# A change to a kernel

A Trainium2 kernel in raw Bass. Each change is traced through the code before it is run; then its result is given, and at the end why.

## The inputs

From the reference program:

~~~python
kernel_name = 'mk_gnn_preln_d2_gnn_r32_b66fb5'
~~~

The reference program's inputs, by name, type and shape:

~~~text
x: float32 [625, 256]
src: int32 [10625]
dst: int32 [10625]
edge_weight: float32 [10625]
L0_gnn_W0: float32 [512, 256]
L0_gnn_b0: float32 [256]
L0_gnn_W1: float32 [512, 256]
L0_gnn_b1: float32 [256]
L0_gnn_W2: float32 [512, 256]
L0_gnn_b2: float32 [256]
L0_gnn_Wf: float32 [1024, 256]
L0_gnn_bf: float32 [256]
L1_gnn_W: float32 [256, 256]
L1_gnn_bias: float32 [256]
L1_gnn_gamma: float32 [256]
L1_gnn_beta: float32 [256]
~~~

## The kernel

This version passes the check below. Parts that the changes do not touch are left out, as marked.

~~~python
from contextlib import ExitStack
import concourse.bass as bass
from concourse import mybir
F32 = mybir.dt.float32
F32R = mybir.dt.float32r
BF16 = mybir.dt.bfloat16
F16 = mybir.dt.float16
I32 = mybir.dt.int32
U8 = mybir.dt.uint8
ALU = mybir.AluOpType
ACT = mybir.ActivationFunctionType
AX = mybir.AxisListType
P = 128
NODES = 625
EDGES = 10625
D = 256
KF = D // P
LAYERS = 3
NB = 5
BLK = NODES // NB
EP = 125
TILES = EDGES // EP
PER = TILES // NB
NODES_E = NODES + 1
HALVES = ((0, 312), (312, NODES_E))
KINDS = 4
WINDOW = 28
MARGIN = 10
PRE = PER + 2
RING = 46
OH = (NB - 1) * BLK + P
SLOW = 5
STAGES = 5
LOW_AFTER = (44, 56, 74)
HEAD_AFTER = 60
EPS = 1e-5
SCALAR_TILES = (0, 6, 10)
assert EP * TILES == EDGES and PER * NB == TILES and BLK * NB == NODES
def window_base(t):
    c, j = divmod(t, PER)
    return BLK * c + 22 * (j // 3) + 7 * (j % 3) - MARGIN
def window_pieces(r):
    out = []
    for t in range(TILES):
        base = window_base(t)
        lo, hi = max(base, BLK * r), min(base + WINDOW, BLK * (r + 1))
        if lo < hi:
            out.append((t, lo - base, lo - BLK * r, hi - lo))
    return out
def last_block(t):
    return min((window_base(t) + WINDOW - 1) // BLK, NB - 1)
class Steps:
    def __init__(self, eng, sem):
        self.eng, self.sem, self.n = eng, sem, 0
    def add(self, ins):
        self.n += 1
        ins.then_inc(self.sem, 1)
        return self.n
    def wait(self, n=None):
        self.eng.wait_ge(self.sem, self.n if n is None else n)
class Groups:
    def __init__(self, filled, banks):
        self.filled, self.banks = filled, banks
        self.index, self.bank, self.read, self.earlier = {}, {}, {}, {}
        self.last = {b: None for b in range(len(banks))}
        self.turn = 0
    def plan(self, names, read, first, banks=None):
        for i, name in enumerate(names):
            b = banks[i] if banks and banks[i] is not None else self.spare[self.turn % len(self.spare)]
            self.turn += not banks or banks[i] is None
            self.index[name] = len(self.index)
            self.bank[name], self.read[name] = self.banks[b], (read, first + i)
            self.earlier[name], self.last[b] = self.last[b], name
    def wait_free(self, eng, name):
        if self.earlier[name] is not None:
            eng.wait_ge(*self.read[self.earlier[name]])
    def wait_filled(self, eng, name):
        eng.wait_ge(self.filled, self.index[name] + 1)
def gnn_kernel(nc, x, src, dst, edge_weight, W0, b0, W1, b1, W2, b2, Wf, bf, W4, b4, gamma, beta, out):
    with ExitStack() as ctx:
        def psum(name, shape, dt):
            return ctx.enter_context(nc.psum_tensor(name, shape, dt))
        def sem(name):
            return ctx.enter_context(nc.semaphore(name))
        arena_base = (nc.sbuf_base + 31) // 32 * 32
        arena_top = [0]
        def size(shape, dt):
            n = 1
            for s in shape[1:]:
                n *= s
            return (n * {F32: 4, F32R: 4, I32: 4, BF16: 2, F16: 2}[dt] + 31) // 32 * 32
        def sb(name, shape, dt):
            t = nc.alloc_sbuf_tensor_at(name, shape, dt, offset=arena_base + arena_top[0])
            arena_top[0] += size(shape, dt)
            return t
        def overlay(start, end, specs):
            made = []
            for name, shape, dt in specs:
                made.append(nc.alloc_sbuf_tensor_at(name, shape, dt, offset=arena_base + start))
                start += size(shape, dt)
            assert start <= end, (start, end)
            return made
        ident = sb("ident", [P, P], F32)
# ... lines 104 to 106 left out
        zeros_bf = sb("zeros_bf", [EP, P], BF16)
        base_id = sb("base_id", [EP, NB, 18], F32)
        flag = sb("flag", [1, 1], I32)
        edge_rows_i = sb("edge_rows_i", [TILES, 2, EP], I32)
        edge_rows = sb("edge_rows", [TILES, 3, EP], F32)
        edge_cols = sb("edge_cols", [EP, 3, TILES], F32)
        weight_rest = sb("weight_rest", [EP, 2, TILES], F32)
        weight_parts = sb("weight_parts", [EP, 3, TILES], BF16)
        parts_f = sb("parts_f", [EP, 3, TILES], F32)
# ... lines 116 to 124 left out
        x_in = sb("x_in", [BLK, NB, D], F32)
        bf_all = sb("bf_all", [BLK, D], F32)
        vec_rows = sb("vec_rows", [6 * KF, P], F32)
        vecs = sb("vecs", [P, 6 * KF], F32)
        stats = sb("stats", [P, NB, 6], F32)
        moments = sb("moments", [P, NB, 2], F32)
        rstd = sb("rstd", [P, NB], F32)
# ... lines 132 to 137 left out
        RAW = 3
        raw = [sb(f"raw{i}", [P, 2 * KF, D], F32) for i in range(RAW)]
        wd = [[sb(f"wd{l}_{s}", [P, KF, D], F32R) for s in ("hi", "lo")] for l in range(LAYERS)]
        wb = [[sb(f"wb{l}_{s}", [P, KF, D], F32R) for s in ("hi", "lo")] for l in range(LAYERS)]
        wf01 = [sb(f"wf01_{s}", [P, 2 * KF, D], F32R) for s in ("hi", "lo")]
# ... lines 143 to 166 left out
        fence = ctx.enter_context(nc.sbuf_tensor("arena", [P, arena_top[0] + 32], U8))
# ... lines 168 to 173 left out
        bias_loaded = sem("bias_loaded")
        raw_loaded = [sem(f"raw_loaded{i}") for i in range(RAW)]
        ident_ready = sem("ident_ready")
        constants_ready = sem("constants_ready")
        pool_steps = sem("pool_steps")
        vector_steps = sem("vector_steps")
        edge_rows_ready = sem("edge_rows_ready")
        edge_cols_ready = sem("edge_cols_ready")
        parts_ready = sem("parts_ready")
        window_ready = sem("window_ready")
        high_window_ready = sem("high_window_ready")
        weighted_windows_ready = sem("weighted_windows_ready")
# ... lines 186 to 196 left out
        variance_ready = sem("variance_ready")
        std_ready = sem("std_ready")
        norm_ready = sem("norm_ready")
        h0_ready = sem("h0_ready")
# ... lines 201 to 209 left out
        u_lo_ready = sem("u_lo_ready")
# ... lines 211 to 217 left out
        weights_t_lo = sem("weights_t_lo")
        vecs_ready = sem("vecs_ready")
        xb_ready = sem("xb_ready")
# ... lines 221 to 224 left out
        h4_lo_ready = sem("h4_lo_ready")
# ... lines 226 to 229 left out
        QUADS = [(f, h) for h in range(2) for f in range(KF)]
        AGG = [(f, h) for f in range(KF) for h in range(2)]
        ROWS = ((0, 4), (4, 5))
        TURNS = [[(r, s) for s in range(4)] for r in range(NB)] + [[(r, 4) for r in range(4)], [(4, 4)]]
        WT_EARLY = 7
        Y_GROUPS = [[(0, b) for b in range(4)], [(0, 4)], [(1, 0), (1, 1)], [(1, 2), (1, 3), (1, 4)]]
        groups = Groups(filled, bank)
        groups.spare = (5, 6, 7)
# ... lines 238 to 246 left out
        groups.spare, groups.turn = (4, 5, 6, 7), 0
# ... lines 248 to 252 left out
        for l in range(1, LAYERS):
            groups.plan([("u", l, b) for b in range(2)], u_lo_ready, NB * l + 1)
            if l == 1:
                groups.plan([("wt", i) for i in range(1, WT_EARLY)], weights_t_lo, 2)
            groups.plan([("u", l, b) for b in range(2, NB)], u_lo_ready, NB * l + 3)
            groups.plan([("own", l, q) for q in range(4)], own_ready, 4 * l + 1)
            groups.plan([("z", l, q) for q in range(4)], z_read, 4 * l + 1, banks=range(4))
            groups.plan([("head", l, b) for b in range(NB)], x1_added, NB * l + 1, banks=(0, 1, None, None, None))
        groups.plan([("head", LAYERS, b) for b in range(NB)], x1_added, NB * LAYERS + 1)
        groups.plan([("wt", i) for i in range(WT_EARLY, len(TURNS))], weights_t_lo, WT_EARLY + 1)
        groups.plan([("h4", b) for b in range(NB)], h4_lo_ready, 1, banks=(0, 1, 2, 3, None))
        groups.plan([("g", b) for b in range(NB)], u_lo_ready, NB * LAYERS + 1)
        groups.plan([("agg", q) for q in range(4)], y_ready, 1, banks=range(4))
        groups.plan([("y", i) for i in range(len(Y_GROUPS))], out_ready, 1)
# ... lines 267 to 274 left out
        def _(sp):
# ... lines 276 to 286 left out
            for i, pairs in enumerate(Y_GROUPS):
# ... lines 288 to 290 left out
                sp.dma_start(out[BLK * b:BLK * (b + n), P * f:P * (f + 1)].rearrange("(b p) d -> p b d", p=BLK),
                             x_in[:, b:b + n, P * f:P * (f + 1)]).then_inc(out_stored, 16)
            sp.wait_ge(out_stored, 16 * len(Y_GROUPS))
        @block.gpsimd
        def _(pool):
            step = Steps(pool, pool_steps)
            step.add(pool.memset(ident[:, :], 0.0))
            step.wait()
            pool.affine_select(out=ident[:, :], in_=ident[:, :], compare_op=ALU.not_equal, fill=1.0,
                               base=0, pattern=[[-1, P]], channel_multiplier=1).then_inc(ident_ready, 1)
            pool.iota(base_id[:, :, :].rearrange("p c (a b) -> p c a b", b=3),
                      [[BLK, NB], [22, 6], [7, 3]], base=-MARGIN, channel_multiplier=0,
                      allow_small_or_imprecise_dtypes=True).then_inc(constants_ready, 1)
            pool.iota(node_id[:, :], [[1, OH]], base=0, channel_multiplier=0,
                      allow_small_or_imprecise_dtypes=True).then_inc(constants_ready, 1)
            pool.memset(ones_f[:, :], 1.0)
            pool.memset(zeros_bf[:, :], 0.0)
            pool.memset(counts[:, :, NODES:NODES_E].bitcast(F32), 0.0)
            pool.memset(h0_hi[:, :, NODES:NODES_E].bitcast(F32), 0.0)
# ... lines 310 to 312 left out
            for k in range(3):
                step.add(pool.tensor_copy(weight_parts[:, k, :], w))
                step.wait()
                if k < 2:
                    step.add(pool.tensor_tensor(weight_rest[:, k, :], w, weight_parts[:, k, :], ALU.subtract))
                    step.wait()
                    w = weight_rest[:, k, :]
            def weighted_windows(c, first=1):
                pool.wait_ge(window_ready, c + 1)
                hot = dst_hot[:, PER * c:PER * (c + 1), :, :]
                for k in range(first, KINDS):
                    part = weight_parts[:, k - 1, PER * c:PER * (c + 1)].unsqueeze(2).to_broadcast([EP, PER, WINDOW])
                    ins = pool.tensor_tensor(hot[:, :, k, :], hot[:, :, 0, :], part, ALU.mult)
                ins.then_inc(weighted_windows_ready, 1)
            def difference(l):
                r = raw[l]
                pool.wait_ge(raw_loaded[l], 16)
                pool.tensor_tensor(r[:, 0:KF, :], r[:, 0:KF, :], r[:, KF:2 * KF, :], ALU.subtract).then_inc(w_diff, 1)
            def low_part(n_hi, lo, source, hi):
                pool.wait_ge(w_hi, n_hi)
                pool.tensor_tensor(lo, source, hi.bitcast(F32), ALU.subtract).then_inc(w_lo_pool, 1)
            def sum_weights(g):
                r, s = divmod(g, NB)
                pool.wait_ge(block_copied, g + 1)
                part = stage[:, g % STAGES, :, :]
                step.add(pool.tensor_tensor(part[:, 1, :], part[:, 1, :], part[:, 2, :], ALU.add))
                step.wait()
                pool.tensor_tensor(weights[:, s, BLK * r:BLK * (r + 1)], part[:, 0, :], part[:, 1, :],
                                   ALU.add).then_inc(weights_summed, 1)
            weighted_windows(0, first=2)
            low_part(1, wb[0][1][:, :, :], raw[0][:, KF:2 * KF, :], wb[0][0][:, :, :])
            difference(0)
            weighted_windows(1)
            low_part(2, wd[0][1][:, :, :], raw[0][:, 0:KF, :], wd[0][0][:, :, :])
            weighted_windows(2)
            difference(1)
            difference(2)
            pool.tensor_copy(parts_f[:, :, :], weight_parts[:, :, :]).then_inc(parts_ready, 1)
            for g in range(NB * NB):
                sum_weights(g)
                if g == 4:
                    weighted_windows(3)
                    pool.wait_ge(bias_loaded, 16)
                    pool.wait_ge(h0_ready, NB)
                    pool.tensor_tensor(x_in[:, :, :], x_in[:, :, :],
                                       bf_all[:, :].unsqueeze(1).to_broadcast([BLK, NB, D]), ALU.add).then_inc(xb_ready, 1)
                if g == 9:
                    weighted_windows(4)
            pool.wait_ge(block_built, NB * NB)
# ... lines 362 to 378 left out
        def _(dve):
            step = Steps(dve, vector_steps)
            dve.wait_ge(edges_loaded, 32)
            dve.tensor_copy(edge_rows[:, 0:2, :], edge_rows_i[:, :, :]).then_inc(edge_rows_ready, 1)
            stds = [0]
            def inverse_std(o, variance):
                stds[0] += 1
                dve.tensor_scalar(o, variance, EPS, None, ALU.add).then_inc(variance_ready, 1)
                dve.wait_ge(std_ready, stds[0])
                step.add(dve.reciprocal(o, o))
                step.wait()
            def moments_of(b):
                step.add(dve.bn_stats(stats[0:BLK, b, :], x_in[:, b, :]))
            def scale_shift(blocks, ready):
                for b in blocks:
                    step.wait(step.n - len(blocks) + 1 if b == blocks[0] else None)
                    last = dve.bn_aggr(moments[0:BLK, b, :], stats[0:BLK, b, :])
                step.add(last)
                step.wait()
                lo, hi = blocks[0], blocks[-1] + 1
                inverse_std(rstd[0:BLK, lo:hi], moments[0:BLK, lo:hi, 1])
                dve.scalar_tensor_tensor(out=shift[0:BLK, lo:hi], in0=moments[0:BLK, lo:hi, 0], scalar=-1.0,
                                         in1=rstd[0:BLK, lo:hi], op0=ALU.mult, op1=ALU.mult).then_inc(ready, 1)
            groups.wait_filled(dve, "edges")
            e3 = groups.bank["edges"][0:EP, 0:3 * TILES].rearrange("p (v t) -> p v t", v=3)
# ... lines 404 to 406 left out
            step.add(dve.tensor_tensor(rel[:, :, :], edge_cols[:, 1, :].rearrange("p (c j) -> p c j", c=NB),
                                       base_id[:, :, 0:PER], ALU.subtract))
            step.wait()
            dve.wait_ge(constants_ready, 3)
            def plain_window(c):
                hot = dst_hot[:, PER * c:PER * (c + 1), :, :]
                ids = node_id[:, 0:WINDOW].unsqueeze(1).to_broadcast([EP, PER, WINDOW])
                at = rel[:, c, :].unsqueeze(2).to_broadcast([EP, PER, WINDOW])
                dve.tensor_tensor(hot[:, :, 0, :], ids, at, ALU.is_equal).then_inc(window_ready, 1)
            def high_window(c):
                hot = dst_hot[:, PER * c:PER * (c + 1), :, :]
                dve.wait_ge(pool_steps, 2)
                dve.wait_ge(window_ready, c + 1)
                part = weight_parts[:, 0, PER * c:PER * (c + 1)].unsqueeze(2).to_broadcast([EP, PER, WINDOW])
                dve.tensor_tensor(hot[:, :, 1, :], hot[:, :, 0, :], part, ALU.mult).then_inc(high_window_ready, 1)
            def source_tile(t):
                if t not in SCALAR_TILES:
                    dve.tensor_scalar(src_hot[:, t % RING, :], node_id[:, :], edge_cols[:, 0, t:t + 1], None,
                                      ALU.is_equal).then_inc(src_hot_vector, 1)
# ... lines 426 to 446 left out
            def low_rows(name, b, n):
                dve.wait_ge(u_hi_ready, n)
                dve.tensor_tensor(u_lo[:, b, :], groups.bank[name][0:BLK, 0:D], u_hi[:, b, :].bitcast(F32),
                                  ALU.subtract).then_inc(u_lo_ready, 1)
# ... lines 451 to 468 left out
            def low_part(n_hi, lo, source, hi):
                dve.wait_ge(w_hi, n_hi)
                dve.tensor_tensor(lo, source, hi.bitcast(F32), ALU.subtract).then_inc(w_lo_vector, 1)
            def low_parts(i):
                if i == 0:
                    low_part(3, wf01[1][:, 0:KF, :], raw[0][:, 0:KF, :], wf01[0][:, 0:KF, :])
                if i in (1, 2):
                    low_part(2 * i + 2, wb[i][1][:, :, :], raw[i][:, KF:2 * KF, :], wb[i][0][:, :, :])
                    low_part(2 * i + 3, wd[i][1][:, :, :], raw[i][:, 0:KF, :], wd[i][0][:, :, :])
                if i == 2:
                    low_part(8, wf01[1][:, KF:2 * KF, :], raw[0][:, KF:2 * KF, :], wf01[0][:, KF:2 * KF, :])
            def count_columns(i):
                lo, hi = ROWS[i]
                groups.wait_filled(dve, ("cnt", i))
                c = groups.bank[("cnt", i)][0:BLK, 0:2 * (hi - lo)].rearrange("p (r two) -> p r two", two=2)[:, :, 0]
                step.add(dve.tensor_scalar(count_cols[:, 0, lo:hi], c, 1.0, None, ALU.max))
                step.wait()
                dve.reciprocal(count_cols[:, 0, lo:hi], count_cols[:, 0, lo:hi])
                dve.tensor_scalar(count_cols[:, 1, lo:hi], c, 1.0, None, ALU.min).then_inc(count_cols_ready, 1)
            def add_head(l, b):
                if l == 0 and b == 0:
                    dve.wait_ge(xb_ready, 1)
                groups.wait_filled(dve, ("head", l, b))
                dve.wait_ge(x1_added, NB * (l - 1) + b + 1) if l else None
                dve.tensor_tensor(x_in[:, b, :], x_in[:, b, :], groups.bank[("head", l, b)][0:BLK, 0:D],
                                  ALU.add).then_inc(x1_added, 1)
            dve.wait_ge(flag_ready, 1)
            general = dve.value_load(flag[0:1, 0:1], min_val=0, max_val=1)
            with dve.If(general > 0):
                dve.wait_ge(parts_ready, 1)
                for r in range(NB):
                    with dve.Fori(0, PER) as j:
                        for i in range(SLOW):
# ... lines 502 to 534 left out
            def turned(i, t):
                b, pairs = groups.bank[("wt", i)], TURNS[i]
                r, s = pairs[0]
                if len(pairs) == 1:
                    return b[0:BLK, 0:BLK], t[:, r, BLK * s:BLK * (s + 1)]
                if pairs[1][0] == r:
                    return b[0:BLK, 0:4 * BLK], t[:, r, BLK * s:BLK * (s + 4)]
                return b[0:BLK, 0:4 * BLK].rearrange("p (r n) -> p r n", r=4), t[:, r:r + 4, BLK * s:BLK * (s + 1)]
            def z_step(l, q):
                f, h = QUADS[q]
                a, e = HALVES[h]
                n = 4 * l + q + 1
                groups.wait_filled(dve, ("z", l, q))
                if l == 0 and f == 0:
                    dve.wait_ge(count_rows_ready, 1 if h == 0 else 3)
                    dve.wait_ge(constants_ready, 4)
                dve.tensor_tensor(pre_t[:, f, a:e], groups.bank[("z", l, q)][:, 0:e - a], inv_count[:, a:e],
                                  ALU.mult).then_inc(z_read, 1)
                dve.wait_ge(z_read, n)
                dve.wait_ge(own_masked, n)
                dve.tensor_tensor(pre_t[:, f, a:e], pre_t[:, f, a:e], own[:, f, a:e], ALU.add).then_inc(z_ready, 1)
            def h_low(l, q):
                f, h = QUADS[q]
                a, e = HALVES[h]
                dve.wait_ge(h_hi_ready, NB + 4 * l + q + 1)
                dve.scalar_tensor_tensor(out=h_lo[l + 1][:, f, a:e], in0=pre_t[:, f, a:e], scalar=0.0,
                                         in1=h_hi[l + 1][:, f, a:e].bitcast(F32), op0=ALU.max,
                                         op1=ALU.subtract).then_inc(h_lo_ready, 1)
            def turned_low(i):
                dve.wait_ge(weights_t_hi, i + 1)
                p, lo = turned(i, weights_lo)
                dve.tensor_tensor(lo, p, turned(i, weights_hi)[1].bitcast(F32), ALU.subtract).then_inc(weights_t_lo, 1)
            for l in range(LAYERS):
                if l >= 1:
# ... lines 569 to 571 left out
                                turned_low(i)
                        low_rows(("u", l, b), b, NB * l + b + 1)
                z_step(l, 0)
                z_step(l, 1)
                if l == 0:
                    count_columns(1)
                h_low(l, 0)
                h_low(l, 1)
                if l == 0:
                    turned_low(0)
# ... lines 582 to 588 left out
            for part in ((0, 1, 2), (3, 4)):
                for b in part:
                    add_head(LAYERS, b)
                for b in part:
                    dve.wait_ge(x1_added, NB * LAYERS + b + 1)
                    moments_of(b)
                scale_shift(part, norm4_ready)
            for b in range(NB):
                dve.wait_ge(h4_hi_ready, b + 1)
                t2 = groups.bank[("h4", b)][:, 0:KF * BLK].rearrange("p (f n) -> p f n", f=KF)
                cols = slice(BLK * b, BLK * (b + 1))
                dve.tensor_tensor(h4_lo[:, :, cols], t2, h4_hi[:, :, cols].bitcast(F32),
                                  ALU.subtract).then_inc(h4_lo_ready, 1)
            for b in range(NB):
                low_rows(("g", b), b, NB * LAYERS + b + 1)
            vec = lambda k, f: vecs[:, KF * k + f:KF * k + f + 1]
            for f in range(KF):
                for h, (a, e) in enumerate(HALVES):
                    q = AGG.index((f, h))
                    groups.wait_filled(dve, ("agg", q))
                    step.add(dve.bn_stats(stats[:, 2 * f + h, :], groups.bank[("agg", q)][:, 0:min(e, NODES) - a]))
                step.wait()
                step.add(dve.bn_aggr(moments[:, f, :], stats[:, 2 * f:2 * f + 2, :].rearrange("p a b -> p (a b)")))
                step.wait()
                stds[0] += 1
                dve.tensor_scalar(rstd[:, f:f + 1], moments[:, f, 1:2], EPS, None, ALU.add).then_inc(variance_ready, 1)
                step.add(dve.tensor_tensor(shift[:, f:f + 1], moments[:, f, 0:1], vec(3, f), ALU.add))
                step.wait()
                step.add(dve.tensor_tensor(shift[:, f:f + 1], vec(3, f), shift[:, f:f + 1], ALU.subtract))
                dve.wait_ge(std_ready, stds[0])
                step.add(dve.reciprocal(rstd[:, f:f + 1], rstd[:, f:f + 1]))
                step.wait()
                step.add(dve.tensor_tensor(rstd[:, f:f + 1], rstd[:, f:f + 1], vec(4, f), ALU.mult))
                step.wait()
                dve.scalar_tensor_tensor(out=shift[:, f:f + 1], in0=shift[:, f:f + 1], scalar=rstd[:, f:f + 1],
                                         in1=vec(5, f), op0=ALU.mult, op1=ALU.add).then_inc(bn_ready, 1)
            for i, pairs in enumerate(Y_GROUPS):
                f, b = pairs[0]
# ... lines 627 to 629 left out
                dve.tensor_tensor(o, o, groups.bank[("y", i)][0:BLK, 0:P * n].rearrange("p (b d) -> p b d", b=n),
                                  ALU.add).then_inc(out_ready, 1)
        @block.scalar
        def _(act):
            act.dma_start(edge_rows[:, 2, :], edge_weight.rearrange("(t p) -> t p", p=EP)).then_inc(edge_weights_loaded, 16)
            act.dma_start(x_in[:, :, :], x.rearrange("(b p) d -> p b d", p=BLK)).then_inc(x_loaded, 16)
            copy = lambda o, i: nc.scalar.activation(o, i, ACT.Copy)
            stds = [0]
            def root(o):
                stds[0] += 1
                act.wait_ge(variance_ready, stds[0])
                nc.scalar.activation(o, o, ACT.Sqrt).then_inc(std_ready, 1)
            def high_part(o, i):
                copy(o, i).then_inc(w_hi, 1)
            tiles_made = [0]
            def source_tile(t):
                if tiles_made[0]:
                    act.wait_ge(src_hot_scalar, tiles_made[0])
                tiles_made[0] += 1
                nc.scalar.activation(distance[:, :], node_id[:, :], ACT.Abs, bias=edge_cols[:, 0, t:t + 1],
                                     scale=-1.0).then_inc(distance_ready, 1)
                act.wait_ge(distance_ready, tiles_made[0])
                nc.scalar.activation(src_hot[:, t % RING, :], distance[:, :], ACT.Relu, bias=1.0,
                                     scale=-1.0).then_inc(src_hot_scalar, 1)
            def high_rows(name, b):
                groups.wait_filled(act, name)
                copy(u_hi[:, b, :], groups.bank[name][0:BLK, 0:D]).then_inc(u_hi_ready, 1)
            def own_terms(l):
                for q, (f, h) in enumerate(QUADS):
                    a, e = HALVES[h]
                    groups.wait_filled(act, ("own", l, q))
                    if l >= 1:
                        act.wait_ge(z_ready, 4 * (l - 1) + q + 1)
                    nc.scalar.activation(own[:, f, a:e], groups.bank[("own", l, q)][:, 0:e - a], ACT.Identity,
                                         bias=vecs[:, KF * l + f:KF * l + f + 1]).then_inc(own_ready, 1)
            act.wait_ge(edge_cols_ready, 1)
            act.wait_ge(constants_ready, 3)
            source_tile(0)
            act.wait_ge(raw_loaded[0], 16)
            high_part(wb[0][0][:, :, :], raw[0][:, KF:2 * KF, :])
            root(rstd[0:BLK, 0:NB])
            act.wait_ge(norm_ready, 1)
            for b in range(NB):
                nc.scalar.activation(h0[:, b, :], x_in[:, b, :], ACT.Relu, bias=shift[0:BLK, b:b + 1],
                                     scale=rstd[0:BLK, b:b + 1]).then_inc(h0_ready, 1)
            for b in range(NB):
                if b == 3:
                    source_tile(6)
                groups.wait_filled(act, ("h0", b))
                t2 = groups.bank[("h0", b)][:, 0:KF * BLK].rearrange("p (f n) -> p f n", f=KF)
                copy(h0_hi[:, :, BLK * b:BLK * (b + 1)], t2).then_inc(h_hi_ready, 1)
            source_tile(10)
            high_rows(("u", 0, 0), 0)
            act.wait_ge(w_diff, 1)
            high_part(wd[0][0][:, :, :], raw[0][:, 0:KF, :])
            for b in range(1, NB):
                high_rows(("u", 0, b), b)
            act.wait_ge(vecs_ready, 1)
            def copy_block(g):
                r, s = divmod(g, NB)
                act.wait_ge(block_built, g + 1)
                if g >= STAGES:
                    act.wait_ge(weights_summed, g - STAGES + 1)
                copy(counts[:, s, BLK * r:BLK * (r + 1)], built[g % NB][0:BLK, 0, 0:BLK])
                copy(stage[:, g % STAGES, :, :], built[g % NB][0:BLK, 1:KINDS, 0:BLK]).then_inc(block_copied, 1)
            for r in range(NB):
                for s in range(NB):
                    copy_block(NB * r + s)
                if r == 0:
                    own_terms(0)
                    act.wait_ge(raw_loaded[0], 32)
                    high_part(wf01[0][:, 0:KF, :], raw[0][:, 0:KF, :])
                    act.wait_ge(w_diff, 3)
                if r in (1, 2):
                    high_part(wb[r][0][:, :, :], raw[r][:, KF:2 * KF, :])
# ... lines 705 to 707 left out
            def count_row(k, i):
                lo, hi = ROWS[i]
                groups.wait_filled(act, ("row", k, i))
                copy((inv_count, has_edge)[k][:, BLK * lo:BLK * hi],
                     groups.bank[("row", k, i)][:, 0:BLK * (hi - lo)]).then_inc(count_rows_ready, 1)
            count_row(0, 0)
            count_row(1, 0)
            act.wait_ge(raw_loaded[1], 32)
            high_part(wf23_hi[:, :, :], raw[1][:, :, :])
            def turned(i):
                b, pairs = groups.bank[("wt", i)], TURNS[i]
                r, s = pairs[0]
                if len(pairs) == 1:
                    return b[0:BLK, 0:BLK], weights_hi[:, r, BLK * s:BLK * (s + 1)]
                if pairs[1][0] == r:
                    return b[0:BLK, 0:4 * BLK], weights_hi[:, r, BLK * s:BLK * (s + 4)]
                return (b[0:BLK, 0:4 * BLK].rearrange("p (r n) -> p r n", r=4),
                        weights_hi[:, r:r + 4, BLK * s:BLK * (s + 1)])
            def turned_high(i):
                groups.wait_filled(act, ("wt", i))
                p, hi = turned(i)
                copy(hi, p).then_inc(weights_t_hi, 1)
            for l in range(LAYERS):
# ... lines 731 to 737 left out
                for q, (f, h) in enumerate(QUADS):
                    a, e = HALVES[h]
                    if l == 0 and q == 2:
                        turned_high(0)
                        count_row(0, 1)
                        count_row(1, 1)
                    act.wait_ge(z_ready, 4 * l + q + 1)
                    nc.scalar.activation(h_hi[l + 1][:, f, a:e], pre_t[:, f, a:e], ACT.Relu).then_inc(h_hi_ready, 1)
                if l == 0:
                    act.wait_ge(raw_loaded[2], 32)
                    high_part(w4[0][:, :, :], raw[2][:, 0:KF, :])
            act.wait_ge(h_lo_ready, 4 * LAYERS)
            n = 0
            for part in ((0, 1, 2), (3, 4)):
                root(rstd[0:BLK, part[0]:part[-1] + 1])
                n += 1
                act.wait_ge(norm4_ready, n)
                for b in part:
                    nc.scalar.activation(h4_rows[:, b, :], x_in[:, b, :], ACT.Relu, bias=shift[0:BLK, b:b + 1],
                                         scale=rstd[0:BLK, b:b + 1]).then_inc(h4_rows_ready, 1)
            for b in range(NB):
                groups.wait_filled(act, ("h4", b))
                t2 = groups.bank[("h4", b)][:, 0:KF * BLK].rearrange("p (f n) -> p f n", f=KF)
                copy(h4_hi[:, :, BLK * b:BLK * (b + 1)], t2).then_inc(h4_hi_ready, 1)
            for b in range(NB):
                high_rows(("g", b), b)
            for f in range(KF):
                root(rstd[:, f:f + 1])
                act.wait_ge(bn_ready, f + 1)
                for h, (a, e) in enumerate(HALVES):
                    e = min(e, NODES)
                    q = AGG.index((f, h))
                    nc.scalar.activation(pre_t[:, f, a:e], groups.bank[("agg", q)][:, 0:e - a], ACT.Relu,
                                         bias=shift[:, f:f + 1], scale=rstd[:, f:f + 1]).then_inc(y_ready, 1)
        @block.tensor
        def _(pe):
            def three(o, lhs, rhs, start, stop):
                (lh, ll), (rh, rl) = lhs, rhs
                pe.matmul(o, lh, rh, start=start, stop=False)
                pe.matmul(o, ll, rh, start=False, stop=False)
                return pe.matmul(o, lh, rl, start=False, stop=stop)
            def fill(name):
                groups.wait_free(pe, name)
                return groups.bank[name]
            pe.wait_ge(ident_ready, 1)
            pe.wait_ge(edge_rows_ready, 1)
            pe.wait_ge(edge_weights_loaded, 16)
# ... lines 785 to 792 left out
            def turn_h0(b):
                pe.wait_ge(h0_ready, b + 1)
                o = fill(("h0", b))
                for f in range(KF):
                    ins = pe.transpose(o[:, BLK * f:BLK * (f + 1)], h0[:, b, P * f:P * (f + 1)], ident[0:BLK, 0:BLK])
                ins.then_inc(filled, 1)
            def project(name, b, lhs, rhs):
                o = fill(name)
                for k in range(len(lhs)):
                    ins = three(o[0:BLK, 0:D], lhs[k], rhs[k], k == 0, k == len(lhs) - 1)
                ins.then_inc(filled, 1)
            def feature_rows(hi, lo, b):
                return [(hi[:, k, BLK * b:BLK * (b + 1)], lo[:, k, BLK * b:BLK * (b + 1)]) for k in range(KF)]
            def neighbour_terms(l, blocks=range(NB)):
                for b in blocks:
                    if l == 0:
                        pe.wait_ge(h0_lo_ready, b + 1)
                        pe.wait_ge(*LO_WB0)
                    elif b in (0, 2):
                        pe.wait_ge(h_lo_ready, 4 * (l - 1) + (2 if b == 0 else 4))
                    project(("u", l, b), b, feature_rows(h_hi[l], h_lo[l], b),
                            [(wb[l][0][:, k, :], wb[l][1][:, k, :]) for k in range(KF)])
            def own_terms(l):
                for q, (f, h) in enumerate(QUADS):
                    a, e = HALVES[h]
                    o = fill(("own", l, q))
                    fc = slice(P * f, P * (f + 1))
                    for k in range(KF):
                        ins = three(o[:, 0:e - a], (wd[l][0][:, k, fc], wd[l][1][:, k, fc]),
                                    (h_hi[l][:, k, a:e], h_lo[l][:, k, a:e]), k == 0, k == KF - 1)
                    ins.then_inc(filled, 1)
            def head(l):
                (wh, c), (wl, _) = wf_of(l, 0), wf_of(l, 1)
                for b in range(NB):
                    if l == LAYERS and b in (0, 2):
                        pe.wait_ge(h_lo_ready, 4 * (l - 1) + (2 if b == 0 else 4))
                    project(("head", l, b), b, feature_rows(h_hi[l], h_lo[l], b),
                            [(wh[:, c + k, :], wl[:, c + k, :]) for k in range(KF)])
            def edges_into(i, r, low):
                cols = groups.bank[("cnt", i)][0:BLK, 2 * (r - ROWS[i][0]):2 * (r - ROWS[i][0]) + 2]
                parts = [counts, counts_lo] if low else [counts]
                pe.wait_ge(block_copied, NB * (r + 1))
                for part in parts:
                    for s in range(NB):
                        ins = pe.matmul(cols, part[:, s, BLK * r:BLK * (r + 1)], ones_r[:, :],
                                        start=(s == 0 and part is counts), stop=(s == NB - 1 and part is parts[-1]),
                                        skip_group_check=True)
                return ins
            def count_rows(i):
                pe.wait_ge(count_cols_ready, i + 1)
                lo, hi = ROWS[i]
                for k in range(2):
                    o = fill(("row", k, i))
                    for b in range(lo, hi):
                        ins = pe.matmul(o[:, BLK * (b - lo):BLK * (b - lo + 1)],
                                        count_cols[:, k, b:b + 1].to_broadcast([BLK, P]), ident[0:BLK, 0:BLK],
                                        start=True, stop=True)
                    ins.then_inc(filled, 1)
            def first_counts(low):
                fill(("cnt", 0))
                for r in range(*ROWS[0]):
                    ins = edges_into(0, r, low)
                ins.then_inc(filled, 1)
# ... lines 856 to 861 left out
            def between(r):
                if r == 0:
                    pe.wait_ge(*LO_WD0)
                    own_terms(0)
                if r == 1:
                    pe.wait_ge(*LO_WF0)
                    head(0)
# ... lines 869 to 901 left out
                def wait_tile(t):
                    made[t in SCALAR_TILES] += 1
                    if t in SCALAR_TILES:
                        pe.wait_ge(src_hot_scalar, made[1])
                    else:
                        pe.wait_ge(src_hot_vector, made[0])
                    if t % PER == 0:
                        pe.wait_ge(high_window_ready, 1)
                        pe.wait_ge(weighted_windows_ready, t // PER + 1)
# ... lines 911 to 913 left out
                    def place(s, i):
                        t, c0, n0, n = pieces[i]
                        return pe.matmul(built[s][:, :, n0:n0 + n], src_hot[:, t % RING, BLK * s:BLK * s + P],
                                         dst_hot[:, t, :, c0:c0 + n], start=(i == 0), stop=(i == len(pieces) - 1),
                                         skip_group_check=True)
# ... lines 919 to 967 left out
            def turn_weights(indices):
                pe.wait_ge(weights_summed, NB * NB)
                for i in indices:
                    o = fill(("wt", i))
                    for n, (r, s) in enumerate(TURNS[i]):
                        ins = pe.transpose(o[0:BLK, BLK * n:BLK * (n + 1)], weights[:, s, BLK * r:BLK * (r + 1)],
                                           ident[0:BLK, 0:BLK])
                    ins.then_inc(filled, 1)
# ... lines 976 to 995 left out
                pe.wait_ge(*(LO_WF1 if l == 1 else LO_WF23))
                head(l)
            head(LAYERS)
            for b in range(NB):
                pe.wait_ge(h4_rows_ready, b + 1)
                o = fill(("h4", b))
                for f in range(KF):
                    ins = pe.transpose(o[:, BLK * f:BLK * (f + 1)], h4_rows[:, b, P * f:P * (f + 1)], ident[0:BLK, 0:BLK])
                ins.then_inc(filled, 1)
            pe.wait_ge(*LO_W4)
            for b in range(NB):
                pe.wait_ge(h4_lo_ready, b + 1)
                project(("g", b), b, feature_rows(h4_hi, h4_lo, b), [(w4[0][:, k, :], w4[1][:, k, :]) for k in range(KF)])
            pe.wait_ge(u_lo_ready, NB * (LAYERS + 1))
            for q, (f, h) in enumerate(AGG):
                a, e = HALVES[h]
                o = fill(("agg", q))
                for k in range(NB):
                    ins = three(o[:, 0:e - a], (u_hi[:, k, P * f:P * (f + 1)], u_lo[:, k, P * f:P * (f + 1)]),
                                (weights_hi[:, k, a:e], weights_lo[:, k, a:e]), k == 0, k == NB - 1)
                ins.then_inc(filled, 1)
            for i, pairs in enumerate(Y_GROUPS):
# ... lines 1018 to 1022 left out
_INS = ['x', 'src', 'dst', 'edge_weight', 'L0_gnn_W0', 'L0_gnn_b0', 'L0_gnn_W1', 'L0_gnn_b1', 'L0_gnn_W2', 'L0_gnn_b2',
        'L0_gnn_Wf', 'L0_gnn_bf', 'L1_gnn_W', 'L1_gnn_bias', 'L1_gnn_gamma', 'L1_gnn_beta']
def kernel(**inputs):
# ... lines 1026 to 1030 left out
    for name in _INS:
        a = _np.ascontiguousarray(inputs[name])
        arrays[f"in_{name}_dram"] = a
        args.append(nc.dram_tensor(f"in_{name}_dram", a.shape, mybir.dt.from_np(a.dtype), kind="ExternalInput").ap())
    args.append(nc.dram_tensor("out_dram", (NODES, D), F32, kind="ExternalOutput").ap())
# ... lines 1036 to 1038 left out
~~~

## The check

Each version is built for the chip and then run in the instruction-level simulator with its race detector on. The run must end, and the outputs must be finite and agree with the reference within bounds. A version can fail by a data race, a semaphore race, a deadlock, NaN or inf, wrong values, a read of memory that it has not written, or a refusal by the build. The simulator fills memory that was never written with NaN and refuses most reads of bytes that still belong to an earlier tile. The race detector takes semaphore waits and drains, with what follows from them, as order. Queue order serves between TensorE's matmuls and transposes, except in the row-tile case below; on another engine it does not order a compute instruction's write after an earlier compute instruction's read, whatever the distance. It also counts as data races, when nothing orders them, two engines on one PSUM bank and 32-partition quadrant, reads included; two matmuls from different row tiles of one tiling mode into one bank and quadrant; and two Pool instructions in which different Q7 cores both read or both write the same 16 partitions, the cores being counted from each operand's start partition. A wait on an engine's compute instruction covers its earlier compute instructions. Most reads of SBUF or PSUM bytes last written under another tensor's name are refused, padding included.

## Change 1, to the kernel above

~~~diff
--- before.py
+++ after.py
@@ -31,8 +31,8 @@
 OH = (NB - 1) * BLK + P
 SLOW = 5
 STAGES = 5
-LOW_AFTER = (44, 56, 74)
-HEAD_AFTER = 60
+LOW_AFTER = (33, 53, 74)
+HEAD_AFTER = 46
 EPS = 1e-5
 SCALAR_TILES = (0, 6, 10)
 assert EP * TILES == EDGES and PER * NB == TILES and BLK * NB == NODES
@@ -107,6 +107,8 @@
         zeros_bf = sb("zeros_bf", [EP, P], BF16)
         base_id = sb("base_id", [EP, NB, 18], F32)
         flag = sb("flag", [1, 1], I32)
+        eps = sb("eps", [P, 1], F32)
+        root_table = sb("root_table", [1, 1], F32)
         edge_rows_i = sb("edge_rows_i", [TILES, 2, EP], I32)
         edge_rows = sb("edge_rows", [TILES, 3, EP], F32)
         edge_cols = sb("edge_cols", [EP, 3, TILES], F32)
@@ -179,7 +181,6 @@
         vector_steps = sem("vector_steps")
         edge_rows_ready = sem("edge_rows_ready")
         edge_cols_ready = sem("edge_cols_ready")
-        parts_ready = sem("parts_ready")
         window_ready = sem("window_ready")
         high_window_ready = sem("high_window_ready")
         weighted_windows_ready = sem("weighted_windows_ready")
@@ -231,7 +232,7 @@
         AGG = [(f, h) for f in range(KF) for h in range(2)]
         ROWS = ((0, 4), (4, 5))
         TURNS = [[(r, s) for s in range(4)] for r in range(NB)] + [[(r, 4) for r in range(4)], [(4, 4)]]
-        WT_EARLY = 7
+        WT_EARLY = 4
         Y_GROUPS = [[(0, b) for b in range(4)], [(0, 4)], [(1, 0), (1, 1)], [(1, 2), (1, 3), (1, 4)]]
         groups = Groups(filled, bank)
         groups.spare = (5, 6, 7)
@@ -253,14 +254,16 @@
         for l in range(1, LAYERS):
             groups.plan([("u", l, b) for b in range(2)], u_lo_ready, NB * l + 1)
             if l == 1:
-                groups.plan([("wt", i) for i in range(1, WT_EARLY)], weights_t_lo, 2)
+                groups.plan([("wt", i) for i in range(1, WT_EARLY)], weights_t_lo, 2, banks=(0, 1, None, None, None, None))
             groups.plan([("u", l, b) for b in range(2, NB)], u_lo_ready, NB * l + 3)
             groups.plan([("own", l, q) for q in range(4)], own_ready, 4 * l + 1)
             groups.plan([("z", l, q) for q in range(4)], z_read, 4 * l + 1, banks=range(4))
             groups.plan([("head", l, b) for b in range(NB)], x1_added, NB * l + 1, banks=(0, 1, None, None, None))
         groups.plan([("head", LAYERS, b) for b in range(NB)], x1_added, NB * LAYERS + 1)
-        groups.plan([("wt", i) for i in range(WT_EARLY, len(TURNS))], weights_t_lo, WT_EARLY + 1)
-        groups.plan([("h4", b) for b in range(NB)], h4_lo_ready, 1, banks=(0, 1, 2, 3, None))
+        groups.plan([("wt", WT_EARLY)], weights_t_lo, WT_EARLY + 1)
+        groups.plan([("h4", b) for b in range(3)], h4_lo_ready, 1, banks=(0, 1, 2))
+        groups.plan([("wt", i) for i in range(WT_EARLY + 1, len(TURNS))], weights_t_lo, WT_EARLY + 2)
+        groups.plan([("h4", b) for b in (3, 4)], h4_lo_ready, 4, banks=(3, None))
         groups.plan([("g", b) for b in range(NB)], u_lo_ready, NB * LAYERS + 1)
         groups.plan([("agg", q) for q in range(4)], y_ready, 1, banks=range(4))
         groups.plan([("y", i) for i in range(len(Y_GROUPS))], out_ready, 1)
@@ -303,6 +306,7 @@
                       allow_small_or_imprecise_dtypes=True).then_inc(constants_ready, 1)
             pool.iota(node_id[:, :], [[1, OH]], base=0, channel_multiplier=0,
                       allow_small_or_imprecise_dtypes=True).then_inc(constants_ready, 1)
+            pool.memset(eps[:, :], EPS)
             pool.memset(ones_f[:, :], 1.0)
             pool.memset(zeros_bf[:, :], 0.0)
             pool.memset(counts[:, :, NODES:NODES_E].bitcast(F32), 0.0)
@@ -343,19 +347,19 @@
             low_part(1, wb[0][1][:, :, :], raw[0][:, KF:2 * KF, :], wb[0][0][:, :, :])
             difference(0)
             weighted_windows(1)
+            pool.wait_ge(bias_loaded, 16)
+            pool.wait_ge(h0_ready, NB)
+            pool.wait_ge(norm_ready, 1)
+            pool.tensor_tensor(x_in[:, :, :], x_in[:, :, :],
+                               bf_all[:, :].unsqueeze(1).to_broadcast([BLK, NB, D]), ALU.add).then_inc(xb_ready, 1)
             low_part(2, wd[0][1][:, :, :], raw[0][:, 0:KF, :], wd[0][0][:, :, :])
             weighted_windows(2)
             difference(1)
             difference(2)
-            pool.tensor_copy(parts_f[:, :, :], weight_parts[:, :, :]).then_inc(parts_ready, 1)
             for g in range(NB * NB):
                 sum_weights(g)
                 if g == 4:
                     weighted_windows(3)
-                    pool.wait_ge(bias_loaded, 16)
-                    pool.wait_ge(h0_ready, NB)
-                    pool.tensor_tensor(x_in[:, :, :], x_in[:, :, :],
-                                       bf_all[:, :].unsqueeze(1).to_broadcast([BLK, NB, D]), ALU.add).then_inc(xb_ready, 1)
                 if g == 9:
                     weighted_windows(4)
             pool.wait_ge(block_built, NB * NB)
@@ -381,22 +385,18 @@
             dve.wait_ge(edges_loaded, 32)
             dve.tensor_copy(edge_rows[:, 0:2, :], edge_rows_i[:, :, :]).then_inc(edge_rows_ready, 1)
             stds = [0]
-            def inverse_std(o, variance):
-                stds[0] += 1
-                dve.tensor_scalar(o, variance, EPS, None, ALU.add).then_inc(variance_ready, 1)
-                dve.wait_ge(std_ready, stds[0])
-                step.add(dve.reciprocal(o, o))
-                step.wait()
             def moments_of(b):
                 step.add(dve.bn_stats(stats[0:BLK, b, :], x_in[:, b, :]))
             def scale_shift(blocks, ready):
                 for b in blocks:
                     step.wait(step.n - len(blocks) + 1 if b == blocks[0] else None)
                     last = dve.bn_aggr(moments[0:BLK, b, :], stats[0:BLK, b, :])
-                step.add(last)
+                last.then_inc(variance_ready, 1)
+                stds[0] += 1
+                dve.wait_ge(std_ready, stds[0])
+                lo, hi = blocks[0], blocks[-1] + 1
+                step.add(dve.reciprocal(rstd[0:BLK, lo:hi], rstd[0:BLK, lo:hi]))
                 step.wait()
-                lo, hi = blocks[0], blocks[-1] + 1
-                inverse_std(rstd[0:BLK, lo:hi], moments[0:BLK, lo:hi, 1])
                 dve.scalar_tensor_tensor(out=shift[0:BLK, lo:hi], in0=moments[0:BLK, lo:hi, 0], scalar=-1.0,
                                          in1=rstd[0:BLK, lo:hi], op0=ALU.mult, op1=ALU.mult).then_inc(ready, 1)
             groups.wait_filled(dve, "edges")
@@ -495,7 +495,9 @@
             dve.wait_ge(flag_ready, 1)
             general = dve.value_load(flag[0:1, 0:1], min_val=0, max_val=1)
             with dve.If(general > 0):
-                dve.wait_ge(parts_ready, 1)
+                dve.wait_ge(pool_steps, 6)
+                step.add(dve.tensor_copy(parts_f[:, :, :], weight_parts[:, :, :]))
+                step.wait()
                 for r in range(NB):
                     with dve.Fori(0, PER) as j:
                         for i in range(SLOW):
@@ -572,9 +574,9 @@
                                 turned_low(i)
                         low_rows(("u", l, b), b, NB * l + b + 1)
                 z_step(l, 0)
-                z_step(l, 1)
                 if l == 0:
                     count_columns(1)
+                z_step(l, 1)
                 h_low(l, 0)
                 h_low(l, 1)
                 if l == 0:
@@ -594,11 +596,15 @@
                     moments_of(b)
                 scale_shift(part, norm4_ready)
             for b in range(NB):
+                if b == 3:
+                    turned_low(WT_EARLY)
                 dve.wait_ge(h4_hi_ready, b + 1)
                 t2 = groups.bank[("h4", b)][:, 0:KF * BLK].rearrange("p (f n) -> p f n", f=KF)
                 cols = slice(BLK * b, BLK * (b + 1))
                 dve.tensor_tensor(h4_lo[:, :, cols], t2, h4_hi[:, :, cols].bitcast(F32),
                                   ALU.subtract).then_inc(h4_lo_ready, 1)
+            for i in range(WT_EARLY + 1, len(TURNS)):
+                turned_low(i)
             for b in range(NB):
                 low_rows(("g", b), b, NB * LAYERS + b + 1)
             vec = lambda k, f: vecs[:, KF * k + f:KF * k + f + 1]
@@ -608,10 +614,10 @@
                     groups.wait_filled(dve, ("agg", q))
                     step.add(dve.bn_stats(stats[:, 2 * f + h, :], groups.bank[("agg", q)][:, 0:min(e, NODES) - a]))
                 step.wait()
-                step.add(dve.bn_aggr(moments[:, f, :], stats[:, 2 * f:2 * f + 2, :].rearrange("p a b -> p (a b)")))
-                step.wait()
                 stds[0] += 1
-                dve.tensor_scalar(rstd[:, f:f + 1], moments[:, f, 1:2], EPS, None, ALU.add).then_inc(variance_ready, 1)
+                dve.bn_aggr(moments[:, f, :],
+                            stats[:, 2 * f:2 * f + 2, :].rearrange("p a b -> p (a b)")).then_inc(variance_ready, 1)
+                dve.wait_ge(variance_ready, stds[0])
                 step.add(dve.tensor_tensor(shift[:, f:f + 1], moments[:, f, 0:1], vec(3, f), ALU.add))
                 step.wait()
                 step.add(dve.tensor_tensor(shift[:, f:f + 1], vec(3, f), shift[:, f:f + 1], ALU.subtract))
@@ -635,10 +641,12 @@
             act.dma_start(x_in[:, :, :], x.rearrange("(b p) d -> p b d", p=BLK)).then_inc(x_loaded, 16)
             copy = lambda o, i: nc.scalar.activation(o, i, ACT.Copy)
             stds = [0]
-            def root(o):
+            act.wait_ge(ident_ready, 1)
+            nc.scalar.activation(root_table[:, :], ident[0:1, 0:1], ACT.Sqrt)
+            def root(o, variance):
                 stds[0] += 1
                 act.wait_ge(variance_ready, stds[0])
-                nc.scalar.activation(o, o, ACT.Sqrt).then_inc(std_ready, 1)
+                nc.scalar.activation(o, variance, ACT.Sqrt, bias=eps[0:o.shape[0], :]).then_inc(std_ready, 1)
             def high_part(o, i):
                 copy(o, i).then_inc(w_hi, 1)
             tiles_made = [0]
@@ -654,8 +662,9 @@
             def high_rows(name, b):
                 groups.wait_filled(act, name)
                 copy(u_hi[:, b, :], groups.bank[name][0:BLK, 0:D]).then_inc(u_hi_ready, 1)
-            def own_terms(l):
-                for q, (f, h) in enumerate(QUADS):
+            def own_terms(l, quads=range(4)):
+                for q in quads:
+                    f, h = QUADS[q]
                     a, e = HALVES[h]
                     groups.wait_filled(act, ("own", l, q))
                     if l >= 1:
@@ -667,7 +676,7 @@
             source_tile(0)
             act.wait_ge(raw_loaded[0], 16)
             high_part(wb[0][0][:, :, :], raw[0][:, KF:2 * KF, :])
-            root(rstd[0:BLK, 0:NB])
+            root(rstd[0:BLK, 0:NB], moments[0:BLK, 0:NB, 1])
             act.wait_ge(norm_ready, 1)
             for b in range(NB):
                 nc.scalar.activation(h0[:, b, :], x_in[:, b, :], ACT.Relu, bias=shift[0:BLK, b:b + 1],
@@ -695,8 +704,9 @@
             for r in range(NB):
                 for s in range(NB):
                     copy_block(NB * r + s)
+                    if r == 0 and s:
+                        own_terms(0, (s - 1,))
                 if r == 0:
-                    own_terms(0)
                     act.wait_ge(raw_loaded[0], 32)
                     high_part(wf01[0][:, 0:KF, :], raw[0][:, 0:KF, :])
                     act.wait_ge(w_diff, 3)
@@ -749,20 +759,24 @@
             act.wait_ge(h_lo_ready, 4 * LAYERS)
             n = 0
             for part in ((0, 1, 2), (3, 4)):
-                root(rstd[0:BLK, part[0]:part[-1] + 1])
+                root(rstd[0:BLK, part[0]:part[-1] + 1], moments[0:BLK, part[0]:part[-1] + 1, 1])
                 n += 1
                 act.wait_ge(norm4_ready, n)
                 for b in part:
                     nc.scalar.activation(h4_rows[:, b, :], x_in[:, b, :], ACT.Relu, bias=shift[0:BLK, b:b + 1],
                                          scale=rstd[0:BLK, b:b + 1]).then_inc(h4_rows_ready, 1)
             for b in range(NB):
+                if b == 3:
+                    turned_high(WT_EARLY)
                 groups.wait_filled(act, ("h4", b))
                 t2 = groups.bank[("h4", b)][:, 0:KF * BLK].rearrange("p (f n) -> p f n", f=KF)
                 copy(h4_hi[:, :, BLK * b:BLK * (b + 1)], t2).then_inc(h4_hi_ready, 1)
+            for i in range(WT_EARLY + 1, len(TURNS)):
+                turned_high(i)
             for b in range(NB):
                 high_rows(("g", b), b)
             for f in range(KF):
-                root(rstd[:, f:f + 1])
+                root(rstd[:, f:f + 1], moments[:, f, 1:2])
                 act.wait_ge(bn_ready, f + 1)
                 for h, (a, e) in enumerate(HALVES):
                     e = min(e, NODES)
@@ -996,7 +1010,10 @@
                 pe.wait_ge(*(LO_WF1 if l == 1 else LO_WF23))
                 head(l)
             head(LAYERS)
+            turn_weights((WT_EARLY,))
             for b in range(NB):
+                if b == 3:
+                    turn_weights(range(WT_EARLY + 1, len(TURNS)))
                 pe.wait_ge(h4_rows_ready, b + 1)
                 o = fill(("h4", b))
                 for f in range(KF):
@@ -1006,11 +1023,12 @@
             for b in range(NB):
                 pe.wait_ge(h4_lo_ready, b + 1)
                 project(("g", b), b, feature_rows(h4_hi, h4_lo, b), [(w4[0][:, k, :], w4[1][:, k, :]) for k in range(KF)])
-            pe.wait_ge(u_lo_ready, NB * (LAYERS + 1))
             for q, (f, h) in enumerate(AGG):
                 a, e = HALVES[h]
                 o = fill(("agg", q))
                 for k in range(NB):
+                    if q == 0:
+                        pe.wait_ge(u_lo_ready, NB * LAYERS + k + 1)
                     ins = three(o[:, 0:e - a], (u_hi[:, k, P * f:P * (f + 1)], u_lo[:, k, P * f:P * (f + 1)]),
                                 (weights_hi[:, k, a:e], weights_lo[:, k, a:e]), k == 0, k == NB - 1)
                 ins.then_inc(filled, 1)
~~~

### Trace

1. Hunks in diff order.
- `LOW_AFTER`, `HEAD_AFTER`: the tile counts after which DVE does low parts and heads.
- New SBUF `eps` [P,1] and `root_table` [1,1].
- `parts_ready` removed.
- `WT_EARLY` 7 to 4; `wt` 1..3 get banks 0, 1 and a spare; tail plan is wt 4, h4 0..2, wt 5..6, h4 3..4.
- Pool: memset of `eps`; bias add into `x_in` moved forward with a `norm_ready` wait; copy into `parts_f` removed.
- DVE: `inverse_std` removed, `bn_aggr` now increments `variance_ready`; `parts_f` copied inside `dve.If`; `count_columns(1)` earlier; `turned_low` among the h4 work; batch-norm steps reordered.
- ACT: early Sqrt on `ident`; `root(o, variance)` with bias `eps`; `own_terms(0)` between copies; `turned_high` in the tail.
- PE: `turn_weights` in the tail; `u_lo_ready` waited per k.

2. `LOW_AFTER`: does DVE wait at tile 33 for something that needs later tiles? `low_parts(0)` waits `w_hi` 3, which ACT raises after row 0 is copied. Row 0 uses tiles with base below 125: t=17 has base 115, t=18 has 122, t=19 has 137-10+... that is 125+7·2-10=129. So tiles to 18 suffice. For 53, `w_hi` 5 follows row 1: t=35 has base 247, t=36 is above 250. At 46, head(0) follows row 1 in `between(1)`. No cycle in the printed parts; the placing code is partly left out.

3. `eps`: who orders it before ACT reads it? The memset follows the second `constants_ready` increment, and ACT waits `constants_ready` 3 before its first `root`. The two iotas give 2; the third increment is in left-out lines (310 to 312 continue the Pool queue after `eps`). If it is there, a wait on it covers `eps`. The printed lines raise no contrary order. As an operand, the Trainium skill (ScalarE: Activation LUTs) allows a per-partition [128,1] bias pointer. `eps[0:o.shape[0], :]` gives 125 or 128 rows, matching `o`.

4. `root_table`: `act.wait_ge(ident_ready, 1)` orders the read after `affine_select`; ident[0,0] is 1.0. Nothing reads the result. Closed.

5. `scale_shift`: DVE no longer waits on its own `bn_aggr`. It waits `std_ready`, which ACT raises after waiting `variance_ready` from the last `bn_aggr`; that covers the earlier ones. DVE's later read of `moments` is ordered through ACT. ACT's new write of `rstd[0:125,0:3]` against its own h0 reads of `rstd`: h0 reads raise `h0_ready`, PE waits it, then ACT waits `filled`. Ordered.

6. Batch norm: f=0 gives `variance_ready` 4, as `stds` was 3 after the three earlier calls. DVE waits that value itself before reading the mean; ACT reads the variance column. Reads only on both sides. `rstd` reciprocal still waits `std_ready`. Closed.

7. `x_in` add on Pool: readers are DVE's `bn_stats` (covered by `norm_ready` 1) and ACT's five h0 activations (`h0_ready` 5). Pool stalls here before `low_part(2...)`; ACT's path to h0 needs `raw_loaded`, `variance_ready` and `norm_ready`, none of which needs Pool's later work in the printed lines. Closed.

8. `own_terms(0, (s - 1,))`: ACT copies g=0 and g=1, then waits for own q=0 before copying g=2. Does PE reach own terms with only two copies? Row 0 fills `built[0..4]`, five distinct banks, so no copy is needed, provided `between(0)` comes before row 1 refills them; its call is left out. Own uses spares 5, 6, 7, and q=3 waits for q=0's `own_ready`, which ACT gives. No cycle seen.

9. Tail order. `TURNS` has 5+2=7 entries, so the old tail was empty. Planned order: head3, wt4, h4 0,1,2, wt5, wt6, h4 3,4, g. PE: `turn_weights((4,))`, h4 0..2, `turn_weights(range(5, 7))`, h4 3,4. Equal. `weights_t_lo` thresholds 5, 6, 7 match DVE's `turned_low(4)`, then 5, 6. Spares rotate over four banks: wt4, wt5, wt6 follow head3 1, 2, 3, and h4_4 follows head3 4; all are freed by `x1_added`. g0..g2 follow wt4..wt6, which DVE reads before `low_rows`. Closed.

10. PE's per-k wait at `agg`: `u_lo_ready` 16 for k=0 comes from `low_rows` g0, after `turned_low(5)` and `(6)` on DVE, so all of `weights_hi` and `weights_lo` is covered. k=4 waits 20. Closed. `count_columns(1)` ahead of `z_step(0, 1)` only adds a wait on an already queued fill, as far as printed.

11. `parts_f` in the branch. The wait `pool_steps` 6: ident memset 1, then copy 2, subtract 3, copy 4, subtract 5, copy 6. All of `weight_parts` is written. Closed for data.

12. The same hunk adds `step.add(dve.tensor_copy(...))` and `step.wait()` under `with dve.If(general > 0):`. What does the count do when the branch is skipped? `Steps.add` does `self.n += 1` in Python while the kernel is built, whatever the runtime flag. The increment of `vector_steps` is attached to the `tensor_copy`, which runs only if the branch is taken. Say n = N before: inside, n = N+1, and the semaphore stays N when `general` is 0.

13. Do later waits use that n? `count_columns(1)` does `step.add(...)` making n N+2 or more, then `step.wait()`: `wait_ge(vector_steps, n)`. The semaphore can reach only one less. DVE stands there; the reciprocal, `count_cols_ready`, the count rows, z and all after never come. The removed `parts_ready` wait had no such count.

14. Which branch does the input take? The window scheme, with 17 edges per node, is the fast path, and the branch is the general fallback with `Fori` over tiles; the flag's computation is left out. With the flag at 1 the counts would agree. Could lines 502 to 534 make up the missing step? They are unseen and unchanged; the printed lines just before the `If` save no `step.n`.

15. Weighing: every other place closes on printed lines or rests on unseen ones. The step counted at build time but run only under the flag leaves DVE's next `step.wait()` after the `If` one short, on every schedule with the flag at 0. The forecast is a hang, with a pass possible only if the left-out branch code rebalances the count or the flag is set.

Verdict before the run: it deadlocks (chance of passing: 27 in 100).

### Result

The version deadlocked.

~~~text
DeadlockException: Deadlock detected!
simulate(): machine quiescent with 19 timeline(s) still parked — deadlock:
  core 0 I-1415: parked on SemWait { wait: SyncWait { sync_type: semaphore, id: 111, ant_name: Some("vector_steps"), wait_mode: sem_ge_imm, wait_value: Some(12), wait_reg: None }, receive_overhead_ns: 7 }
  core 0 I-144: parked on SemWait { wait: SyncWait { sync_type: semaphore, id: 159, ant_name: Some("out_ready"), wait_mode: sem_ge_imm, wait_value: Some(1), wait_reg: None }, receive_overhead_ns: 0 }
  core 0 I-1841: parked on SemWait { wait: SyncWait { sync_type: semaphore, id: 137, ant_name: Some("filled"), wait_mode: sem_ge_imm, wait_value: Some(24), wait_reg: None }, receive_overhead_ns: 8 }
[cut]
~~~

## Trying a fix

Steps 12 and 13 found this fault: I-1415 is parked on `vector_steps` at 12, an engine unnamed by the cut message on `filled` at 24. The branch needs its own completion semaphore, outside `Steps`; a copy before the `If` would run needlessly on the fast path.

~~~diff
--- before.py
+++ after.py
@@ -182,4 +182,5 @@
         edge_rows_ready = sem("edge_rows_ready")
         edge_cols_ready = sem("edge_cols_ready")
+        parts_ready = sem("parts_ready")
         window_ready = sem("window_ready")
         high_window_ready = sem("high_window_ready")
@@ -497,6 +498,6 @@
             with dve.If(general > 0):
                 dve.wait_ge(pool_steps, 6)
-                step.add(dve.tensor_copy(parts_f[:, :, :], weight_parts[:, :, :]))
-                step.wait()
+                dve.tensor_copy(parts_f[:, :, :], weight_parts[:, :, :]).then_inc(parts_ready, 1)
+                dve.wait_ge(parts_ready, 1)
                 for r in range(NB):
                     with dve.Fori(0, PER) as j:
~~~

The increment and its only wait are now skipped or run together, so `step.n` after the `If` matches `vector_steps` with the flag at 0. The semaphore count returns to what it was before the change. What remains at risk is what the hang hid: the new tail order, the earlier `count_columns(1)` and the left-out `constants_ready` increments behind `eps`. The printed plans and waits agree, so a pass is likely. Chance of passing: 88 in 100.

The patched version passed the check.

The run confirms that the program ends with correct values once the copy no longer counts in `Steps`; the patched version was not run on a chip. The patch cures the fault, adds no order on the path with the flag at 0 and gives up only the removal of the name `parts_ready`. The first run hung on a skipped step, so this input skips the branch: the new copy and its wait were built but not exercised. The hang had not hidden the read of `eps`: in the printed lines ACT's first `root` comes before its block copies, and the count columns need those copies. No printed line shows another place to mend.

## Why change 1 failed

The rule comes from the code: a wait on a count kept at build time must be met by the increments that run on every path that leads to the wait. Before the change Pool raised `parts_ready` on every run, and only the wait for it stood in the branch, so `step.n` was untouched. A chip would hang too (not run); the Trainium skill's page on debugging hangs lists unsatisfiable semaphore waits as a cause.

The trace in hindsight. Steps 12 and 13 decided it. Step 12 holds, and so does step 13 in that a later `step.wait()` is one short. Step 13 went too far in naming `count_columns(1)` as the wait that parks; `count_columns(0)`, whose call is left out, has to run before `z_step(0, 0)`, which needs its count rows, so `count_columns(0)` or a left-out wait before it parked first. Step 14 took the branch as likely untaken, since the flag's computation is left out; the failing run settles it, and also that the lines left out of the branch did not rebalance the count. Step 3 rested on an unseen third `constants_ready` increment, step 8 on the unseen banks of `built` and the unseen plan of `own` for layer 0, and step 2 partly on unseen placing code. The patched version keeps those edits, so its run met no failure there.

To carry over. When an instruction that raises a build-time-counted semaphore moves into a runtime `If`, check that every wait on that count outside the branch can still be met when the branch is skipped.
